# A change to a kernel

A Trainium2 kernel in Tile for eight cores. Each change is traced through the code before it is run; then its result is given, and at the end why.

## The inputs

From the reference program:

~~~python
kernel_name = 'mk_adj_resnorm_d1_adj_r2_d9d0b1'
_drawn_inputs = setup_float32
def setup_float32(seed: int=0):
    np.random.seed(seed)
    _w = jnp.asarray
    def _rec_inputs():
        import jax
        import jax.numpy as jnp
        _gk = jax.random.key(0)
        x = -0.0005207 + 1.001 * jax.random.normal(jax.random.fold_in(_gk, 1), (8192, 128), jnp.float32)
        _a = jax.random.bernoulli(jax.random.fold_in(_gk, 2), 0.000488281, (8192, 8192))
        _a = jnp.logical_or(_a, jnp.swapaxes(_a, -1, -2))
        _a = jnp.logical_or(_a, jnp.eye(8192, dtype=bool))
        _af = _a.astype(jnp.float32)
        adj = _af
        return (x, adj)
    x, adj = _rec_inputs()
    def _L0_gnn_setup():
        import jax, jax.numpy as jnp
        import numpy as np
        NEG_INF = -9000000000000000.0
        NEG_SLOPE = 0.2
        key = jax.random.key(0)
        k1, k2, k3, k4 = jax.random.split(key, 4)
        N, d_in, d_out = (4096, 128, 128)
        x = jax.random.normal(k1, (N, d_in), dtype=jnp.float32)
        adj = jax.random.randint(k2, (N, N), 0, 2).astype(jnp.float32)
        W = jax.random.normal(k3, (d_in, d_out), dtype=jnp.float32) * (1.0 / np.sqrt(d_in))
        a = jax.random.normal(k4, (2 * d_out,), dtype=jnp.float32) * (1.0 / np.sqrt(2 * d_out))
        return {'x': x, 'adj': adj, 'W': W, 'a': a}
    _L0_gnn_all = _L0_gnn_setup()
    _L0_gnn_in = {k: v for k, v in _L0_gnn_all.items() if k in ('W', 'a')}
    del _L0_gnn_all
    return {'x': x, 'adj': adj, 'L0_gnn_W': _L0_gnn_in['W'], 'L0_gnn_a': _L0_gnn_in['a']}
def setup_float32(seed=0):
    import zlib
    import numpy as np
    out = dict(_drawn_inputs(seed))
    spreads = {}
    factors = {}
    for name, (base, spread) in spreads.items():
        noise = np.random.default_rng([zlib.crc32(name.encode()), seed]).standard_normal(out[name].shape)
        drawn = base * np.exp(spread * noise) if base else spread * noise
        out[name] = jnp.asarray(drawn.astype(out[name].dtype))
    for name, factor in factors.items():
        out[name] = (out[name] * factor).astype(out[name].dtype)
    return out
def setup_inputs():
    return {k: jnp.asarray(v).astype(jnp.bfloat16) for k, v in setup_float32(0).items()}
~~~

## The kernel

This version passes the check below.

~~~python
from concourse import bass, mybir
BF = mybir.dt.bfloat16
F32 = mybir.dt.float32
Alu = mybir.AluOpType
Act = mybir.ActivationFunctionType
AX = mybir.AxisListType
N = 8192
D = 128
R = 1024
NT = N // 128
RT = R // 128
G = 32
def input_shard_spec():
    return {"adj": (("core_a", "core_b", "hbm"), None)}
def kernel(tc, ins, outs):
    nc = tc.nc
    x, adj, W, a = ins["x"], ins["adj"], ins["L0_gnn_W"], ins["L0_gnn_a"]
    out = outs[0]
    pid = nc.sync.partition_id()
    with (
        tc.sbuf_pool(name="const", bufs=1) as cp,
        tc.sbuf_pool(name="adjp", bufs=4) as ap_,
        tc.sbuf_pool(name="work", bufs=3) as wp,
    ):
        w_sb = cp.tile([128, D], BF, name="w_sb")
        a_sb = cp.tile([128, 2, D], BF, name="a_sb")
        nc.scalar.dma_start(out=w_sb[:], in_=W[:, :])
        nc.scalar.dma_start(out=a_sb[:], in_=a[:].rearrange("(o k d) -> o k d", o=1, k=2).to_broadcast([128, 2, D]))
        x_own = cp.tile([128, RT, D], BF, name="x_own")
        nc.sync.dma_start(out=x_own[:], in_=x[bass.ds(pid * R, R), :].rearrange("(p t) d -> p t d", t=RT))
        XC = 4
        x_all = []
        for c in range(XC):
            xt = cp.tile([128, G // XC, 2, D], BF, name=f"x_all{c}")
            rows = N // XC
            nc.sync.dma_start(
                out=xt[:],
                in_=x[c * rows:(c + 1) * rows, :].rearrange("(g p e) d -> p g e d", p=128, e=2),
            )
            x_all.append(xt)
        adjd = cp.tile([128, RT], BF, name="adjd")
        flat = adj[:, :].flatten()
        nc.sync.dma_start(
            out=adjd[:],
            in_=flat[bass.ds(pid * R, R, N + 1)].rearrange("(p t) -> p t", t=RT),
        )
        ident_f = cp.tile([128, 128], F32, name="ident_f")
        nc.gpsimd.memset(ident_f[:], 1.0)
        nc.gpsimd.affine_select(out=ident_f[:], in_=ident_f[:], pattern=[[-1, 128]], compare_op=Alu.is_equal,
                                fill=0.0, base=0, channel_multiplier=1)
        ident = cp.tile([128, 128], BF, name="ident")
        nc.vector.tensor_copy(ident[:], ident_f[:])
        ones2 = cp.tile([2, 128], F32, name="ones2")
        nc.vector.memset(ones2[:], 1.0)
        rec = cp.tile([128, D + 1], F32, name="rec")
        nc.vector.tensor_copy(rec[:, 0:D - 1], ident_f[:, 0:D - 1])
        nc.vector.tensor_scalar(rec[:, D - 1:D], ident_f[:, D - 1:D], 1.0, None, Alu.subtract)
        nc.vector.tensor_copy(rec[:, D:D + 1], ident_f[:, D - 1:D])
        prod = cp.tile([128, 2, D], F32, name="prod")
        wa = cp.tile([128, 2], F32, name="wa")
        for k in range(2):
            nc.vector.tensor_tensor(prod[:, k, :], a_sb[:, k, :], w_sb[:], Alu.mult)
        nc.vector.tensor_reduce(out=wa[:], in_=prod[:], axis=AX.X, op=Alu.add)
        wa4 = cp.tile([128, 4], BF, name="wa4")
        wlo = cp.tile([128, 2], F32, name="wlo")
        nc.vector.tensor_copy(wa4[:, 0:2], wa[:])
        nc.vector.tensor_tensor(wlo[:], wa[:], wa4[:, 0:2], Alu.subtract)
        nc.vector.tensor_copy(wa4[:, 2:4], wlo[:])
        wsb = cp.tile([128, 2, 128], BF, name="wsb")
        for k in range(2):
            nc.vector.tensor_scalar(wsb[:, k, :], ident_f[:], 0.0, wa4[:, 2 * k:2 * k + 1], Alu.mult, Alu.add)
        wmean = cp.tile([128, 1], F32, name="wmean")
        nc.vector.tensor_reduce(out=wmean[:], in_=w_sb[:], axis=AX.X, op=Alu.add)
        nc.vector.tensor_scalar(wmean[:], wmean[:], -1.0 / D, None, Alu.mult)
        wc = cp.tile([128, D], BF, name="wc")
        nc.vector.tensor_scalar(wc[:], w_sb[:], wmean[:], None, Alu.add)
        xT = cp.tile([128, NT + RT, 128], BF, name="xT")
        tcol = cp.tile([128, NT], F32, name="tcol")
        scol = cp.tile([128, RT, 2], F32, name="scol")
        rb = cp.tile([128, R], BF, name="rb")
        b_col = cp.tile([128, NT], F32, name="b_col")
        c_col = cp.tile([128, NT], F32, name="c_col")
        mx = cp.tile([128, 2], F32, name="mx")
        tm = cp.tile([128, 4], F32, name="tm")
        dfix = cp.tile([128, RT], F32, name="dfix")
        cown = cp.tile([128, RT], F32, name="cown")
        def xtile(n):
            if n >= NT:
                return x_own[:, n - NT, :]
            g, e = n // 2, n % 2
            return x_all[g // (G // XC)][:, g % (G // XC), e, :]
        with tc.psum_pool(name="ph", bufs=1) as php:
            sc = php.tile([128, NT + RT, 4], F32, name="sc")
            order = list(range(NT, NT + RT)) + list(range(NT))
            for blk in range((NT + RT) // 8):
                pt = php.tile([128, 8, 128], BF, name="pt", bufs=2)
                ids = order[blk * 8:blk * 8 + 8]
                for k, n in enumerate(ids):
                    nc.tensor.transpose(pt[:, k, :], xtile(n), ident[:])
                dst = xT[:, ids[0]:ids[0] + 8, :]
                if blk % 2 == 0:
                    nc.vector.tensor_copy(dst, pt[:])
                else:
                    nc.scalar.copy(dst, pt[:])
                for n in ids:
                    nc.tensor.matmul(sc[:, n, :], xT[:, n, :], wa4[:], start=True, stop=True)
            sbc = php.tile([128, R], F32, name="sbc")
            for h in range(2):
                for k in range(2):
                    nc.tensor.matmul(sbc[:, h * 512:(h + 1) * 512], wsb[:, k, :],
                                     xT[:, NT + h * 4:NT + h * 4 + 4, :].rearrange("p t j -> p (t j)"),
                                     start=k == 0, stop=k == 1)
            sc_sb = cp.tile([128, NT + RT, 4], F32, name="sc_sb")
            nc.vector.tensor_copy(sc_sb[:], sc[:])
            nc.vector.tensor_tensor(tcol[:], sc_sb[:, 0:NT, 1], sc_sb[:, 0:NT, 3], Alu.add)
            nc.vector.tensor_tensor(scol[:], sc_sb[:, NT:NT + RT, 0:2], sc_sb[:, NT:NT + RT, 2:4], Alu.add)
            nc.vector.tensor_reduce(out=mx[:, 0:1], in_=tcol[:], axis=AX.X, op=Alu.max)
            nc.vector.tensor_reduce(out=mx[:, 1:2], in_=tcol[:], axis=AX.X, op=Alu.min)
            nc.vector.tensor_scalar(mx[:, 1:2], mx[:, 1:2], -1.0, None, Alu.mult)
            mt = php.tile([2, 128], F32, name="mt")
            nc.tensor.transpose(mt[:], mx[:], ident_f[:])
            m2 = cp.tile([2, 1], F32, name="m2")
            nc.vector.tensor_reduce(out=m2[:], in_=mt[:], axis=AX.X, op=Alu.max)
            m2d = cp.tile([2, 2], F32, name="m2d")
            nc.vector.tensor_scalar(m2d[:], ident_f[0:2, 0:2], m2[:], None, Alu.mult)
            mb = php.tile([128, 2], F32, name="mb")
            nc.tensor.matmul(mb[:], ones2[:], m2d[:], start=True, stop=True)
            nc.vector.tensor_copy(tm[:, 0:2], mb[:])
            nc.vector.tensor_scalar(tm[:, 2:3], tm[:, 0:1], -0.8, None, Alu.mult)
            nc.vector.tensor_scalar(tm[:, 3:4], tm[:, 0:1], -0.2, None, Alu.mult)
            nc.scalar.activation(b_col[:], tcol[:], Act.Exp, bias=tm[:, 2:3], scale=0.8)
            nc.scalar.activation(c_col[:], tcol[:], Act.Exp, bias=tm[:, 3:4], scale=0.2)
            sr = cp.tile([128, R], F32, name="sr")
            nc.vector.tensor_scalar(sr[:], sbc[:], tm[:, 0:1], 0.0, Alu.add, Alu.max)
            nc.scalar.activation(rb[:], sr[:], Act.Exp, scale=-0.8)
            so = cp.tile([128, RT], F32, name="so")
            nc.vector.tensor_scalar(so[:], scol[:, :, 0], tm[:, 0:1], 0.0, Alu.add, Alu.max)
            ro = cp.tile([128, RT], F32, name="ro")
            bo = cp.tile([128, RT], F32, name="bo")
            nc.scalar.activation(ro[:], so[:], Act.Exp, scale=-0.8)
            nc.scalar.activation(bo[:], scol[:, :, 1], Act.Exp, bias=tm[:, 2:3], scale=0.8)
            nc.scalar.activation(cown[:], scol[:, :, 1], Act.Exp, bias=tm[:, 3:4], scale=0.2)
            nc.vector.tensor_tensor(bo[:], bo[:], ro[:], Alu.max)
            nod = cp.tile([128, RT], F32, name="nod")
            nc.vector.tensor_scalar(nod[:], adjd[:], 0.0, None, Alu.is_le)
            nc.vector.tensor_tensor(dfix[:], bo[:], nod[:], Alu.mult)
        xw = cp.tile([128, NT + RT, D], BF, name="xw")
        nc.vector.tensor_copy(xw[:, 0:NT, D - 1], c_col[:])
        nc.vector.tensor_copy(xw[:, NT:NT + RT, D - 1], cown[:])
        y_all = cp.tile([128, RT, D], BF, name="y_all")
        every = cp.tile([128, 8, RT, D], BF, name="every")
        with tc.psum_pool(name="pm", bufs=1) as pmp:
            zT = pmp.tile([128, R], F32, name="zT")
            def make_xw(blk):
                pw = pmp.tile([128, 4, D], F32, name="pw", bufs=2)
                for k in range(4):
                    n = blk * 4 + k
                    nc.tensor.matmul(pw[:, k, :], xT[:, n, :], wc[:], start=True, stop=True)
                for k in range(4):
                    n = blk * 4 + k
                    sc_ap = c_col[:, n:n + 1] if n < NT else cown[:, n - NT:n - NT + 1]
                    nc.scalar.activation(xw[:, n, 0:D - 1], pw[:, k, 0:D - 1], Act.Copy, scale=sc_ap)
            dg = cp.tile([128, RT, 128], BF, name="dg")
            JC = 1024
            adj_v = adj[:, :].rearrange("(p t) j -> p t j", t=RT)
            at = None
            for g in range(G):
                if g % (JC // 256) == 0:
                    at = ap_.tile([128, RT, JC], BF, name="at")
                    c = g // (JC // 256)
                    nc.sync.dma_start(out=at[:], in_=adj_v[:, :, c * JC:(c + 1) * JC])
                j0 = (g % (JC // 256)) * 256
                if g % 2 == 0:
                    make_xw(g // 2)
                pt = pmp.tile([128, 2, RT, 128], BF, name="pta", bufs=2)
                for e in range(2):
                    for t in range(RT):
                        nc.tensor.transpose(pt[:, e, t, :], at[:, t, j0 + e:j0 + 256:2], ident[:])
                gt = wp.tile([128, 2, R], BF, name="gt")
                for e in range(2):
                    nc.vector.tensor_scalar(gt[:, e, :], rb[:], b_col[:, 2 * g + e:2 * g + e + 1], None, Alu.max)
                pT = wp.tile([128, 2, R], BF, name="pT")
                nc.vector.tensor_tensor(pT[:].rearrange("p e r -> p (e r)"),
                                        pt[:].rearrange("p e t r -> p (e t r)"),
                                        gt[:].rearrange("p e r -> p (e r)"), Alu.mult)
                for e in range(2):
                    for h in range(2):
                        nc.tensor.matmul(zT[:, h * 512:(h + 1) * 512], xw[:, 2 * g + e, :],
                                         pT[:, e, h * 512:(h + 1) * 512],
                                         start=(g == 0 and e == 0), stop=(g == G - 1 and e == 1))
                if g == 2:
                    for b in range(2):
                        make_xw(NT // 4 + b)
                    for t in range(RT):
                        nc.vector.tensor_scalar(dg[:, t, :], ident[:], dfix[:, t:t + 1], None, Alu.mult)
                        nc.tensor.matmul(zT[:, t * 128:(t + 1) * 128], xw[:, NT + t, :], dg[:, t, :],
                                         start=False, stop=False, skip_group_check=True)
            zs = cp.tile([128, R], F32, name="zs")
            nc.scalar.copy(zs[:, 0:512], zT[:, 0:512])
            nc.vector.tensor_copy(zs[:, 512:1024], zT[:, 512:1024])
            v = cp.tile([128, RT, D], F32, name="v")
            st = cp.tile([128, RT, 6], F32, name="st")
            ag = cp.tile([128, RT, 2], F32, name="ag")
            rs = cp.tile([128, RT], F32, name="rs")
            for t in range(RT):
                ph = pmp.tile([128, D + 1], F32, name="pw", bufs=2)
                nc.tensor.matmul(ph[:], zs[:, t * 128:(t + 1) * 128], rec[:], start=True, stop=True)
                nc.vector.reciprocal(rs[:, t:t + 1], ph[:, D:D + 1])
                nc.vector.scalar_tensor_tensor(v[:, t, :], ph[:, 0:D], rs[:, t:t + 1], x_own[:, t, :], Alu.mult, Alu.add)
                nc.vector.bn_stats(st[:, t, :], v[:, t, :])
                nc.vector.bn_aggr(ag[:, t, :], st[:, t, :])
            eps = cp.tile([128, 1], F32, name="eps")
            nc.vector.memset(eps[:], 1e-5)
            rstd = cp.tile([128, RT], F32, name="rstd")
            nc.scalar.activation(rstd[:], ag[:, :, 1], Act.Sqrt, bias=eps[:])
            nc.vector.reciprocal(rstd[:], rstd[:])
            for t in range(RT):
                nc.vector.tensor_scalar(y_all[:, t, :], v[:, t, :], ag[:, t, 0:1], rstd[:, t:t + 1], Alu.subtract, Alu.mult)
        with tc.collective(replica_groups=[list(range(8))], shared_outs=[every[:]], sems=1) as cc:
            (recv,) = cc.sems
            inc = cc.remote_dma_broadcast_einops(
                every[:].rearrange("p r t d -> p r (t d)"), y_all[:].rearrange("p t d -> p (t d)"),
                remote_sem=recv, repeat="R p f -> S p R f")
            cc.wait_inc(recv, inc, acquire=[every[:]])
        nc.sync.dma_start(out=out[:, :].rearrange("(r p t) d -> p r t d", r=8, p=128), in_=every[:])
~~~

## The check

Each version is built for the chip and then run in the instruction-level simulator with its race detector on. The run must end, and the outputs must be finite and agree with the reference within bounds. A version can fail by a data race, a semaphore race, a deadlock, NaN or inf, wrong values, a read of memory that it has not written, or a refusal by the build. The simulator fills memory that was never written with NaN and refuses most reads of bytes that still belong to an earlier tile. Tile gives a tile its slot at its first write; tiles of one tag take their slots in the order in which the code first writes them, while other ready work may be reordered; a deadlock over slots is found when the kernel is built.

## Change 1, to the kernel above

~~~diff
--- before.py
+++ after.py
@@ -16,18 +16,13 @@
     nc = tc.nc
     x, adj, W, a = ins["x"], ins["adj"], ins["L0_gnn_W"], ins["L0_gnn_a"]
     out = outs[0]
-    pid = nc.sync.partition_id()
     with (
         tc.sbuf_pool(name="const", bufs=1) as cp,
-        tc.sbuf_pool(name="adjp", bufs=4) as ap_,
+        tc.sbuf_pool(name="adjp", bufs=3) as ap_,
         tc.sbuf_pool(name="work", bufs=3) as wp,
     ):
         w_sb = cp.tile([128, D], BF, name="w_sb")
         a_sb = cp.tile([128, 2, D], BF, name="a_sb")
-        nc.scalar.dma_start(out=w_sb[:], in_=W[:, :])
-        nc.scalar.dma_start(out=a_sb[:], in_=a[:].rearrange("(o k d) -> o k d", o=1, k=2).to_broadcast([128, 2, D]))
-        x_own = cp.tile([128, RT, D], BF, name="x_own")
-        nc.sync.dma_start(out=x_own[:], in_=x[bass.ds(pid * R, R), :].rearrange("(p t) d -> p t d", t=RT))
         XC = 4
         x_all = []
         for c in range(XC):
@@ -38,12 +33,29 @@
                 in_=x[c * rows:(c + 1) * rows, :].rearrange("(g p e) d -> p g e d", p=128, e=2),
             )
             x_all.append(xt)
+        nc.scalar.dma_start(out=w_sb[:], in_=W[:, :])
+        nc.scalar.dma_start(out=a_sb[:], in_=a[:].rearrange("(o k d) -> o k d", o=1, k=2).to_broadcast([128, 2, D]))
+        pid = nc.gpsimd.partition_id()
+        x_own = cp.tile([128, RT, D], BF, name="x_own")
+        nc.gpsimd.dma_start(out=x_own[:], in_=x[bass.ds(pid * R, R), :].rearrange("(p t) d -> p t d", t=RT))
         adjd = cp.tile([128, RT], BF, name="adjd")
         flat = adj[:, :].flatten()
-        nc.sync.dma_start(
+        nc.gpsimd.dma_start(
             out=adjd[:],
             in_=flat[bass.ds(pid * R, R, N + 1)].rearrange("(p t) -> p t", t=RT),
         )
+        JC = 1024
+        CP = JC // 256
+        adj_v = adj[:, :].rearrange("(p t) j -> p t j", t=RT)
+        adj_t = []
+        def load_adj(c):
+            at = ap_.tile([128, RT, JC], BF, name="at")
+            nc.sync.dma_start(out=at[:], in_=adj_v[:, :, c * JC:(c + 1) * JC])
+            adj_t.append(at)
+        zero = cp.tile([128, 512], BF, name="zero")
+        nc.vector.memset(zero[:], 0.0)
+        eps = cp.tile([128, 1], F32, name="eps")
+        nc.vector.memset(eps[:], 1e-5)
         ident_f = cp.tile([128, 128], F32, name="ident_f")
         nc.gpsimd.memset(ident_f[:], 1.0)
         nc.gpsimd.affine_select(out=ident_f[:], in_=ident_f[:], pattern=[[-1, 128]], compare_op=Alu.is_equal,
@@ -52,10 +64,12 @@
         nc.vector.tensor_copy(ident[:], ident_f[:])
         ones2 = cp.tile([2, 128], F32, name="ones2")
         nc.vector.memset(ones2[:], 1.0)
+        every = cp.tile([128, 8, RT, D], BF, name="every")
+        nc.gpsimd.memset(every[:], 0.0)
         rec = cp.tile([128, D + 1], F32, name="rec")
-        nc.vector.tensor_copy(rec[:, 0:D - 1], ident_f[:, 0:D - 1])
-        nc.vector.tensor_scalar(rec[:, D - 1:D], ident_f[:, D - 1:D], 1.0, None, Alu.subtract)
-        nc.vector.tensor_copy(rec[:, D:D + 1], ident_f[:, D - 1:D])
+        nc.gpsimd.tensor_copy(rec[:, 0:D - 1], ident_f[:, 0:D - 1])
+        nc.gpsimd.tensor_scalar(rec[:, D - 1:D], ident_f[:, D - 1:D], 1.0, None, Alu.subtract)
+        nc.gpsimd.tensor_copy(rec[:, D:D + 1], ident_f[:, D - 1:D])
         prod = cp.tile([128, 2, D], F32, name="prod")
         wa = cp.tile([128, 2], F32, name="wa")
         for k in range(2):
@@ -68,22 +82,23 @@
         nc.vector.tensor_copy(wa4[:, 2:4], wlo[:])
         wsb = cp.tile([128, 2, 128], BF, name="wsb")
         for k in range(2):
-            nc.vector.tensor_scalar(wsb[:, k, :], ident_f[:], 0.0, wa4[:, 2 * k:2 * k + 1], Alu.mult, Alu.add)
+            nc.vector.tensor_scalar(wsb[:, k, :], zero[:, 0:128], wa4[:, 2 * k:2 * k + 1], None, Alu.add)
         wmean = cp.tile([128, 1], F32, name="wmean")
         nc.vector.tensor_reduce(out=wmean[:], in_=w_sb[:], axis=AX.X, op=Alu.add)
         nc.vector.tensor_scalar(wmean[:], wmean[:], -1.0 / D, None, Alu.mult)
         wc = cp.tile([128, D], BF, name="wc")
         nc.vector.tensor_scalar(wc[:], w_sb[:], wmean[:], None, Alu.add)
         xT = cp.tile([128, NT + RT, 128], BF, name="xT")
+        xw = cp.tile([128, NT + RT, D], BF, name="xw")
+        nc.gpsimd.memset(xw[:, :, D - 1:D], 1.0)
         tcol = cp.tile([128, NT], F32, name="tcol")
         scol = cp.tile([128, RT, 2], F32, name="scol")
-        rb = cp.tile([128, R], BF, name="rb")
+        rb = cp.tile([128, 2, 512], BF, name="rb")
         b_col = cp.tile([128, NT], F32, name="b_col")
         c_col = cp.tile([128, NT], F32, name="c_col")
         mx = cp.tile([128, 2], F32, name="mx")
         tm = cp.tile([128, 4], F32, name="tm")
         dfix = cp.tile([128, RT], F32, name="dfix")
-        cown = cp.tile([128, RT], F32, name="cown")
         def xtile(n):
             if n >= NT:
                 return x_own[:, n - NT, :]
@@ -91,135 +106,164 @@
             return x_all[g // (G // XC)][:, g % (G // XC), e, :]
         with tc.psum_pool(name="ph", bufs=1) as php:
             sc = php.tile([128, NT + RT, 4], F32, name="sc")
-            order = list(range(NT, NT + RT)) + list(range(NT))
-            for blk in range((NT + RT) // 8):
+            sbc = php.tile([128, 2, 512], F32, name="sbc")
+            for k in range(10):
+                nc.tensor.matmul(sbc[:, k % 2, :], zero[:, 0:128], zero[:], start=True, stop=True)
+            order = list(range(NT)) + list(range(NT, NT + RT))
+            NB = (NT + RT) // 8
+            def stage_t(blk):
                 pt = php.tile([128, 8, 128], BF, name="pt", bufs=2)
-                ids = order[blk * 8:blk * 8 + 8]
-                for k, n in enumerate(ids):
-                    nc.tensor.transpose(pt[:, k, :], xtile(n), ident[:])
-                dst = xT[:, ids[0]:ids[0] + 8, :]
-                if blk % 2 == 0:
-                    nc.vector.tensor_copy(dst, pt[:])
+                for k in range(8):
+                    nc.tensor.transpose(pt[:, k, :], xtile(blk * 8 + k), ident[:])
+                if blk % 3 == 2:
+                    nc.scalar.copy(xT[:, blk * 8:blk * 8 + 8, :], pt[:])
                 else:
-                    nc.scalar.copy(dst, pt[:])
-                for n in ids:
+                    nc.vector.tensor_copy(xT[:, blk * 8:blk * 8 + 8, :], pt[:])
+            def stage_s(blk):
+                for k in range(8):
+                    n = blk * 8 + k
                     nc.tensor.matmul(sc[:, n, :], xT[:, n, :], wa4[:], start=True, stop=True)
-            sbc = php.tile([128, R], F32, name="sbc")
+            def stage_w(hb):
+                pw = php.tile([128, 4, D], F32, name="pw", bufs=2)
+                for k in range(4):
+                    nc.tensor.matmul(pw[:, k, :], xT[:, hb * 4 + k, :], wc[:], start=True, stop=True)
+                if hb % 3 == 2:
+                    nc.vector.tensor_copy(xw[:, hb * 4:hb * 4 + 4, 0:D - 1], pw[:, :, 0:D - 1])
+                else:
+                    nc.scalar.copy(xw[:, hb * 4:hb * 4 + 4, 0:D - 1], pw[:, :, 0:D - 1])
+            for blk in range(NB):
+                stage_t(blk)
+                if blk == 0:
+                    load_adj(0)
+                if blk >= 1:
+                    stage_s(blk - 1)
+                if blk >= 3:
+                    stage_w(blk - 3)
+            stage_s(NB - 1)
             for h in range(2):
                 for k in range(2):
-                    nc.tensor.matmul(sbc[:, h * 512:(h + 1) * 512], wsb[:, k, :],
-                                     xT[:, NT + h * 4:NT + h * 4 + 4, :].rearrange("p t j -> p (t j)"),
+                    nc.tensor.matmul(sbc[:, h, :], wsb[:, k, :], xT[:, NT:NT + RT, h * 64:(h + 1) * 64],
                                      start=k == 0, stop=k == 1)
             sc_sb = cp.tile([128, NT + RT, 4], F32, name="sc_sb")
             nc.vector.tensor_copy(sc_sb[:], sc[:])
             nc.vector.tensor_tensor(tcol[:], sc_sb[:, 0:NT, 1], sc_sb[:, 0:NT, 3], Alu.add)
-            nc.vector.tensor_tensor(scol[:], sc_sb[:, NT:NT + RT, 0:2], sc_sb[:, NT:NT + RT, 2:4], Alu.add)
             nc.vector.tensor_reduce(out=mx[:, 0:1], in_=tcol[:], axis=AX.X, op=Alu.max)
-            nc.vector.tensor_reduce(out=mx[:, 1:2], in_=tcol[:], axis=AX.X, op=Alu.min)
-            nc.vector.tensor_scalar(mx[:, 1:2], mx[:, 1:2], -1.0, None, Alu.mult)
-            mt = php.tile([2, 128], F32, name="mt")
-            nc.tensor.transpose(mt[:], mx[:], ident_f[:])
+            nc.vector.tensor_reduce(out=mx[:, 1:2], in_=tcol[:], axis=AX.X, op=Alu.min, negate=True)
+            mm = php.tile([128, 256], F32, name="mm")
+            nc.tensor.transpose(mm[0:2, 0:128], mx[:], ident_f[:])
             m2 = cp.tile([2, 1], F32, name="m2")
-            nc.vector.tensor_reduce(out=m2[:], in_=mt[:], axis=AX.X, op=Alu.max)
+            nc.vector.tensor_reduce(out=m2[:], in_=mm[0:2, 0:128], axis=AX.X, op=Alu.max)
             m2d = cp.tile([2, 2], F32, name="m2d")
             nc.vector.tensor_scalar(m2d[:], ident_f[0:2, 0:2], m2[:], None, Alu.mult)
-            mb = php.tile([128, 2], F32, name="mb")
-            nc.tensor.matmul(mb[:], ones2[:], m2d[:], start=True, stop=True)
-            nc.vector.tensor_copy(tm[:, 0:2], mb[:])
-            nc.vector.tensor_scalar(tm[:, 2:3], tm[:, 0:1], -0.8, None, Alu.mult)
-            nc.vector.tensor_scalar(tm[:, 3:4], tm[:, 0:1], -0.2, None, Alu.mult)
+            nc.tensor.matmul(mm[:, 128:130], ones2[:], m2d[:], start=True, stop=True)
+            nc.vector.tensor_scalar(tm[:, 2:3], mm[:, 128:129], -0.8, None, Alu.mult)
+            nc.vector.tensor_scalar(tm[:, 3:4], mm[:, 128:129], -0.2, None, Alu.mult)
+            nc.vector.tensor_copy(tm[:, 0:2], mm[:, 128:130])
             nc.scalar.activation(b_col[:], tcol[:], Act.Exp, bias=tm[:, 2:3], scale=0.8)
+            for h in range(2):
+                nc.scalar.activation(rb[:, h, :], sbc[:, h, :], Act.Exp, bias=tm[:, 2:3], scale=-0.8)
+                nc.vector.tensor_scalar(rb[:, h, :], rb[:, h, :], 1.0, None, Alu.min)
             nc.scalar.activation(c_col[:], tcol[:], Act.Exp, bias=tm[:, 3:4], scale=0.2)
-            sr = cp.tile([128, R], F32, name="sr")
-            nc.vector.tensor_scalar(sr[:], sbc[:], tm[:, 0:1], 0.0, Alu.add, Alu.max)
-            nc.scalar.activation(rb[:], sr[:], Act.Exp, scale=-0.8)
-            so = cp.tile([128, RT], F32, name="so")
-            nc.vector.tensor_scalar(so[:], scol[:, :, 0], tm[:, 0:1], 0.0, Alu.add, Alu.max)
-            ro = cp.tile([128, RT], F32, name="ro")
-            bo = cp.tile([128, RT], F32, name="bo")
-            nc.scalar.activation(ro[:], so[:], Act.Exp, scale=-0.8)
-            nc.scalar.activation(bo[:], scol[:, :, 1], Act.Exp, bias=tm[:, 2:3], scale=0.8)
-            nc.scalar.activation(cown[:], scol[:, :, 1], Act.Exp, bias=tm[:, 3:4], scale=0.2)
-            nc.vector.tensor_tensor(bo[:], bo[:], ro[:], Alu.max)
-            nod = cp.tile([128, RT], F32, name="nod")
-            nc.vector.tensor_scalar(nod[:], adjd[:], 0.0, None, Alu.is_le)
-            nc.vector.tensor_tensor(dfix[:], bo[:], nod[:], Alu.mult)
-        xw = cp.tile([128, NT + RT, D], BF, name="xw")
-        nc.vector.tensor_copy(xw[:, 0:NT, D - 1], c_col[:])
-        nc.vector.tensor_copy(xw[:, NT:NT + RT, D - 1], cown[:])
+            for hb in range((NB - 3), 2 * NB):
+                stage_w(hb)
+        nc.vector.tensor_tensor(scol[:], sc_sb[:, NT:NT + RT, 0:2], sc_sb[:, NT:NT + RT, 2:4], Alu.add)
+        ro = cp.tile([128, RT], F32, name="ro")
+        bo = cp.tile([128, RT], F32, name="bo")
+        cown = cp.tile([128, RT], F32, name="cown")
+        nc.scalar.activation(ro[:], scol[:, :, 0], Act.Exp, bias=tm[:, 2:3], scale=-0.8)
+        nc.scalar.activation(bo[:], scol[:, :, 1], Act.Exp, bias=tm[:, 2:3], scale=0.8)
+        nc.scalar.activation(cown[:], scol[:, :, 1], Act.Exp, bias=tm[:, 3:4], scale=0.2)
+        nc.vector.tensor_scalar(ro[:], ro[:], 1.0, None, Alu.min)
+        nc.vector.tensor_tensor(bo[:], bo[:], ro[:], Alu.max)
+        nc.vector.tensor_tensor(bo[:], bo[:], cown[:], Alu.mult)
+        nod = cp.tile([128, RT], F32, name="nod")
+        nc.vector.tensor_scalar(nod[:], adjd[:], 0.0, None, Alu.is_le)
+        nc.vector.tensor_tensor(dfix[:], bo[:], nod[:], Alu.mult)
         y_all = cp.tile([128, RT, D], BF, name="y_all")
-        every = cp.tile([128, 8, RT, D], BF, name="every")
-        with tc.psum_pool(name="pm", bufs=1) as pmp:
-            zT = pmp.tile([128, R], F32, name="zT")
-            def make_xw(blk):
-                pw = pmp.tile([128, 4, D], F32, name="pw", bufs=2)
-                for k in range(4):
-                    n = blk * 4 + k
-                    nc.tensor.matmul(pw[:, k, :], xT[:, n, :], wc[:], start=True, stop=True)
-                for k in range(4):
-                    n = blk * 4 + k
-                    sc_ap = c_col[:, n:n + 1] if n < NT else cown[:, n - NT:n - NT + 1]
-                    nc.scalar.activation(xw[:, n, 0:D - 1], pw[:, k, 0:D - 1], Act.Copy, scale=sc_ap)
-            dg = cp.tile([128, RT, 128], BF, name="dg")
-            JC = 1024
-            adj_v = adj[:, :].rearrange("(p t) j -> p t j", t=RT)
-            at = None
-            for g in range(G):
-                if g % (JC // 256) == 0:
-                    at = ap_.tile([128, RT, JC], BF, name="at")
-                    c = g // (JC // 256)
-                    nc.sync.dma_start(out=at[:], in_=adj_v[:, :, c * JC:(c + 1) * JC])
-                j0 = (g % (JC // 256)) * 256
-                if g % 2 == 0:
-                    make_xw(g // 2)
-                pt = pmp.tile([128, 2, RT, 128], BF, name="pta", bufs=2)
+        dg = cp.tile([128, RT, 128], BF, name="dg")
+        POOL_PAIRS = {g for g in range(2, G - 4) if g % 8 in (2, 5, 7)}
+        with tc.psum_pool(name="pm", bufs=1, reuse_waits="tile") as pmp:
+            pts, pTs = {}, {}
+            def stage_tr(g):
+                if g % CP == 0 and g > 0:
+                    load_adj(g // CP)
+                at = adj_t[g // CP]
+                j0 = (g % CP) * 256
+                pt = pmp.tile([128, 2, 2, RT, 64], BF, name="pta", bufs=3)
                 for e in range(2):
                     for t in range(RT):
-                        nc.tensor.transpose(pt[:, e, t, :], at[:, t, j0 + e:j0 + 256:2], ident[:])
-                gt = wp.tile([128, 2, R], BF, name="gt")
+                        for h in range(2):
+                            q = slice(h * 64, (h + 1) * 64)
+                            nc.tensor.transpose(pt[:, h, e, t, :], at[q, t, j0 + e:j0 + 256:2], ident[q, q])
+                pts[g] = pt
+            def stage_ew(g):
+                gt = wp.tile([128, 2, 2, 512], BF, name="gt", bufs=4)
                 for e in range(2):
-                    nc.vector.tensor_scalar(gt[:, e, :], rb[:], b_col[:, 2 * g + e:2 * g + e + 1], None, Alu.max)
-                pT = wp.tile([128, 2, R], BF, name="pT")
-                nc.vector.tensor_tensor(pT[:].rearrange("p e r -> p (e r)"),
-                                        pt[:].rearrange("p e t r -> p (e t r)"),
-                                        gt[:].rearrange("p e r -> p (e r)"), Alu.mult)
+                    n = 2 * g + e
+                    nc.vector.tensor_scalar(gt[:, :, e, :], rb[:], b_col[:, n:n + 1], c_col[:, n:n + 1], Alu.max, Alu.mult)
+                pT = wp.tile([128, 2, 2, 512], BF, name="pT", bufs=6)
+                f = lambda ap: ap.rearrange("p h e r -> p (h e r)")
+                pin = pts[g][:].rearrange("p h e t q -> p (h e t q)")
+                if g in POOL_PAIRS:
+                    av = wp.tile([128, 2048], BF, name="av", bufs=2)
+                    nc.scalar.copy(av[:], pin)
+                    nc.gpsimd.tensor_tensor(f(pT[:]), av[:], f(gt[:]), Alu.mult)
+                else:
+                    nc.vector.tensor_tensor(f(pT[:]), pin, f(gt[:]), Alu.mult)
+                pTs[g] = pT
+            zT = pmp.tile([128, 2, 512], F32, name="zT")
+            done = []
+            def stage_mm(g):
                 for e in range(2):
                     for h in range(2):
-                        nc.tensor.matmul(zT[:, h * 512:(h + 1) * 512], xw[:, 2 * g + e, :],
-                                         pT[:, e, h * 512:(h + 1) * 512],
-                                         start=(g == 0 and e == 0), stop=(g == G - 1 and e == 1))
-                if g == 2:
-                    for b in range(2):
-                        make_xw(NT // 4 + b)
+                        nc.tensor.matmul(zT[:, h, :], xw[:, 2 * g + e, :], pTs[g][:, h, e, :],
+                                         start=(not done and e == 0), stop=(len(done) == G - 1 and e == 1))
+                done.append(g)
+                if len(done) == 6:
                     for t in range(RT):
-                        nc.vector.tensor_scalar(dg[:, t, :], ident[:], dfix[:, t:t + 1], None, Alu.mult)
-                        nc.tensor.matmul(zT[:, t * 128:(t + 1) * 128], xw[:, NT + t, :], dg[:, t, :],
+                        nc.scalar.activation(dg[:, t, :], ident[:], Act.Copy, scale=dfix[:, t:t + 1])
+                        nc.tensor.matmul(zT[:, :, t * 64:(t + 1) * 64], xw[:, NT + t, :],
+                                         dg[:, t, :].rearrange("p (h q) -> p h q", h=2),
                                          start=False, stop=False, skip_group_check=True)
-            zs = cp.tile([128, R], F32, name="zs")
-            nc.scalar.copy(zs[:, 0:512], zT[:, 0:512])
-            nc.vector.tensor_copy(zs[:, 512:1024], zT[:, 512:1024])
+            sched = []
+            for b in range(G // 2 + 3):
+                for g in (2 * b, 2 * b + 1):
+                    if g < G:
+                        stage_tr(g)
+                        stage_ew(g)
+                for g in range(G):
+                    lag = 3 if g in POOL_PAIRS else 1
+                    if g // 2 + lag == b:
+                        stage_mm(g)
+            zs = cp.tile([128, 2, 512], F32, name="zs")
+            nc.scalar.copy(zs[:, 0, :], zT[:, 0, :])
+            nc.vector.tensor_copy(zs[:, 1, :], zT[:, 1, :])
             v = cp.tile([128, RT, D], F32, name="v")
             st = cp.tile([128, RT, 6], F32, name="st")
             ag = cp.tile([128, RT, 2], F32, name="ag")
             rs = cp.tile([128, RT], F32, name="rs")
-            for t in range(RT):
-                ph = pmp.tile([128, D + 1], F32, name="pw", bufs=2)
-                nc.tensor.matmul(ph[:], zs[:, t * 128:(t + 1) * 128], rec[:], start=True, stop=True)
-                nc.vector.reciprocal(rs[:, t:t + 1], ph[:, D:D + 1])
-                nc.vector.scalar_tensor_tensor(v[:, t, :], ph[:, 0:D], rs[:, t:t + 1], x_own[:, t, :], Alu.mult, Alu.add)
-                nc.vector.bn_stats(st[:, t, :], v[:, t, :])
-                nc.vector.bn_aggr(ag[:, t, :], st[:, t, :])
-            eps = cp.tile([128, 1], F32, name="eps")
-            nc.vector.memset(eps[:], 1e-5)
             rstd = cp.tile([128, RT], F32, name="rstd")
-            nc.scalar.activation(rstd[:], ag[:, :, 1], Act.Sqrt, bias=eps[:])
-            nc.vector.reciprocal(rstd[:], rstd[:])
-            for t in range(RT):
-                nc.vector.tensor_scalar(y_all[:, t, :], v[:, t, :], ag[:, t, 0:1], rstd[:, t:t + 1], Alu.subtract, Alu.mult)
-        with tc.collective(replica_groups=[list(range(8))], shared_outs=[every[:]], sems=1) as cc:
-            (recv,) = cc.sems
-            inc = cc.remote_dma_broadcast_einops(
-                every[:].rearrange("p r t d -> p r (t d)"), y_all[:].rearrange("p t d -> p (t d)"),
-                remote_sem=recv, repeat="R p f -> S p R f")
-            cc.wait_inc(recv, inc, acquire=[every[:]])
-        nc.sync.dma_start(out=out[:, :].rearrange("(r p t) d -> p r t d", r=8, p=128), in_=every[:])
+            PC = 2
+            for c in range(RT // PC):
+                ts_ = slice(c * PC, (c + 1) * PC)
+                for t in range(c * PC, (c + 1) * PC):
+                    ph = pmp.tile([128, D + 1], F32, name="pta", bufs=3)
+                    nc.tensor.matmul(ph[:], zs[:, :, t * 64:(t + 1) * 64], rec[:], start=True, stop=True)
+                    nc.vector.reciprocal(rs[:, t:t + 1], ph[:, D:D + 1])
+                    nc.vector.scalar_tensor_tensor(v[:, t, :], ph[:, 0:D], rs[:, t:t + 1], x_own[:, t, :], Alu.mult, Alu.add)
+                    nc.vector.bn_stats(st[:, t, :], v[:, t, :])
+                    nc.vector.bn_aggr(ag[:, t, :], st[:, t, :])
+                nc.scalar.activation(rstd[:, ts_], ag[:, ts_, 1], Act.Sqrt, bias=eps[:])
+                nc.vector.reciprocal(rstd[:, ts_], rstd[:, ts_])
+                for t in range(c * PC, (c + 1) * PC):
+                    nc.vector.tensor_scalar(y_all[:, t, :], v[:, t, :], ag[:, t, 0:1], rstd[:, t:t + 1], Alu.subtract, Alu.mult)
+        NP = RT // PC
+        out_v = out[:, :].rearrange("(r p t) d -> p r t d", r=8, p=128)
+        with tc.collective(replica_groups=[list(range(8))], shared_outs=[every[:]], sems=NP) as cc:
+            for c in range(NP):
+                ts_ = slice(c * PC, (c + 1) * PC)
+                inc = cc.remote_dma_broadcast_einops(
+                    every[:, :, ts_, :].rearrange("p r t d -> p r (t d)"), y_all[:, ts_, :].rearrange("p t d -> p (t d)"),
+                    remote_sem=cc.sems[c], repeat="R p f -> S p R f")
+                cc.wait_inc(cc.sems[c], inc, acquire=[every[:, :, ts_, :]])
+                nc.sync.dma_start(out=out_v[:, :, ts_, :], in_=every[:, :, ts_, :])
~~~

### Trace

1. Hunks in order.
- `pid`, `x_own` and `adjd` move to the gpsimd queue. `adjp` goes from 4 to 3 bufs.
- `load_adj`, `zero`, `eps` and an early `every` memset appear. `rec` moves to gpsimd.
- `wsb` is built from `zero`. `xw[:, :, 127]` is set to 1.0. `rb` becomes [128,2,512].
- The `ph` phase is restaged with `stage_t`, `stage_s` and `stage_w`, plus ten dummy matmuls. `mt` and `mb` merge into `mm`.
- The scale c moves from `xw` into `gt`. The clamp becomes a min after the Exp.
- The main loop is software-pipelined. `pta` has 3 bufs, transposes work on 64-partition halves, and some products go to gpsimd.
- `zT` is [128,2,512], and the diagonal matmul writes `zT[:, :, t * 64:(t + 1) * 64]`.
- The tail runs in four chunks, with four semaphores.

2. Loads. `adj` is sharded to 1024 rows, so element `pid*R + i*(N+1)` is row i, column pid*1024+i, the diagonal. `pid` comes from gpsimd and both DMAs that use it are on gpsimd. They are plain copies, legal on that queue.

3. SBUF space. The const pool is about 94 KB, `adjp` 3×16384 = 49152, and work is 4×4096 + 6×4096 + 2×4096 = 49152. That is about 192,500 bytes against roughly 212,992, so there is room.

4. PSUM space. `ph`: `sc` 1 bank, `sbc` 2, `pt` 2, `pw` 2, `mm` 1, total 8. `pm`: `pta` 2×8×64×2×2 = 4096 bytes, 2 banks × 3 = 6, plus `zT` 2, total 8. The tail tile named `pta` is 516 bytes and takes one of those slots.

5. Does each staged read find its bytes? `stage_t(8)` covers n = 64..71, which is `x_own`. `stage_s` runs on blocks 0 to 7 in the loop and 8 after it. `stage_w` runs on hb 0..5 for blk 3..8, then 6..17, together 18×4 = 72 tiles. `stage_w(5)` needs block 2, already copied. Column 127 of `xw` comes from the memset, columns 0..126 from `stage_w`. Nothing is left unwritten.

6. Values. The old weight was max(rb,b), with c in `xw`. Now `gt` is max(rb,b)·c, and `dfix` gains `cown`. The old `exp(-0.8*max(s+tmax,0))` equals min(exp(-0.8s-0.8tmax),1), which is the new form with `bias=tm[:, 2:3]`. The ones column gives the denominator. `negate=True` affects only row 1 of the maximum, and `tm[:, 1:2]` is read nowhere.

7. Index order. Output row p of tile t has h = p//64 and q = p%64. `sbc` takes `xT[:, NT:NT + RT, h * 64:...]` in order (t,q). `pt[:, h, e, t, :]` holds 64 values of q, and `pT[:, h, e, :]` is (t,q) again. `zs[:, :, t*64:(t+1)*64]` gives (h,q) = p. All agree.

8. Half transposes. For h=1 the operands are `at[64:128, ...]` and `ident[64:128, 64:128]`, K=64 and N=64, both starting at partition 64. Could row tiles 0 and 64 write one bank together? The Trainium skill's PSUM page says such writes collide and leaves their synchronization to software. One h block is 2×8×64×2 = 2048 bytes, exactly a bank, so `pt[:, 0]` and `pt[:, 1]` lie in different banks. The outermost h settles it.

9. Slots of `pT`, 6 bufs. The pool set is g%8 in {2,5,7}, from 2 to 27. Before new writes in trip b the live tiles are both of b-1, plus pool tiles of b-2 and b-3. At b=4 these are 6, 7, 5 and 2. The new 8 and 9 make 6, which fits. At b=1, tiles 0,1 and 2,3 make 4. At b=15 the live ones are 28, 29 and 27, plus 30 and 31, which is 5. For its slot `pta` g waits only on a `stage_ew` that comes earlier in the code, and `adjp` tile 3 at g=12 waits on g=0..3. No cycle appears.

10. Accumulation flags. `stage_mm(0)` runs first, at b=1; with `done` empty, e=0 starts both banks. The last call, at b=16, is g=31, with `len(done)` 31. Every g is covered. The sixth completed call inserts the diagonal terms with `start=False` into bits already set.

11. The diagonal output. `zT[:, :, t * 64:(t + 1) * 64]` has shape [128,2,64]. Its h step is 512 fp32 = 2048 bytes. For t=0 the bytes are 0..255 of the first bank and 0..255 of the second; for t=7 they are 1792..2047 of each. Is one matmul allowed to do that? The Trainium skill's PSUM page states that a single trn2 matmul instruction can target only one bank. Only 128 columns are written, so a count limit of 512 is met, but the bank rule is not. The replaced line, `zT[:, t * 128:(t + 1) * 128]`, stayed within one bank. This is a direct breach on every schedule.

12. Shapes of other matmuls. `sbc[:, h, :]` is [128,512] while its moving operand is [128,8,64]. Counts match, ranks do not; the removed line flattened its operand. The printed lines do not show whether the builder compares ranks. A smaller suspicion of the same kind.

13. Engines. gpsimd reads only `av` and `gt`, both in SBUF. `nc.vector.tensor_tensor` has one PSUM input, `pin`. `tensor_scalar` on `gt` has two fp32 pointer scalars, which share a dtype as required. `mm[:, 128:130]` is written after `m2` has read columns 0..127, through `m2d`.

14. The collective. `every[:, :, ts_, :]` is a disjoint slice per chunk, each with its own `cc.sems[c]`. The output DMA follows `wait_inc` with `acquire` on that slice. The early memset of `every` precedes the collective, which names `every` in `shared_outs`; how its ready signal is placed is not printed.

15. Weighing. Layout, slots, flags and values hold. What stands is the diagonal matmul with an output in two banks, certain on any schedule and met at build. The rank mismatch points the same way. If the build checks only the element count, the arithmetic would come out right. The forecast is a refusal, held with moderate confidence.

Verdict before the run: the build refuses it (chance of passing: 45 in 100).

### Result

The version was refused by the build.

~~~text
AssertionError: matmul: the stationary operand (lhsT) lowers to [[1024, 128], [512, 2], [1, 64]], which must be a [K, M] pattern with exactly one free dimension (got 3 dims including the partition dim); slice or rearrange lhsT so its free dims merge (the compiler back end: "RHS AP can only have one free dimension")
~~~

## Trying a fix

The message refuses a stationary operand that lowers to `[[1024, 128], [512, 2], [1, 64]]`. The only printed one of that form is `zs[:, :, t * 64:(t + 1) * 64]` in the tail matmul. Change 1 made `zs` `[128, 2, 512]` in fp32, so a row is 1024 elements, the h step is 512 and each half supplies 64 columns. The old slice `zs[:, t * 128:(t + 1) * 128]` was one run. At step 512, two runs of 64 cannot merge. The repair here puts the 128 columns of tile t side by side, in the order (h, q) that `x_own` and the output rows need. The two copies out of `zT` already touch every element, so they can regroup it without another pass; splitting the matmul by h would change its output partitions. Every other printed `lhsT`, such as `xw[:, NT + t, :]` or `wsb[:, k, :]`, has one free dimension.

~~~diff
--- before.py
+++ after.py
@@ -236,7 +236,7 @@
                     if g // 2 + lag == b:
                         stage_mm(g)
-            zs = cp.tile([128, 2, 512], F32, name="zs")
-            nc.scalar.copy(zs[:, 0, :], zT[:, 0, :])
-            nc.vector.tensor_copy(zs[:, 1, :], zT[:, 1, :])
+            zs = cp.tile([128, RT, 128], F32, name="zs")
+            nc.scalar.copy(zs[:, :, 0:64], zT[:, 0, :].rearrange("p (t q) -> p t q", t=RT))
+            nc.vector.tensor_copy(zs[:, :, 64:128], zT[:, 1, :].rearrange("p (t q) -> p t q", t=RT))
             v = cp.tile([128, RT, D], F32, name="v")
             st = cp.tile([128, RT, 6], F32, name="st")
@@ -249,5 +249,5 @@
                 for t in range(c * PC, (c + 1) * PC):
                     ph = pmp.tile([128, D + 1], F32, name="pta", bufs=3)
-                    nc.tensor.matmul(ph[:], zs[:, :, t * 64:(t + 1) * 64], rec[:], start=True, stop=True)
+                    nc.tensor.matmul(ph[:], zs[:, t, :], rec[:], start=True, stop=True)
                     nc.vector.reciprocal(rs[:, t:t + 1], ph[:, D:D + 1])
                     nc.vector.scalar_tensor_tensor(v[:, t, :], ph[:, 0:D], rs[:, t:t + 1], x_own[:, t, :], Alu.mult, Alu.add)
~~~

`zs[:, t, :]` is one run of 128 elements, and position h*64+q holds column t*64+q of half h, so the rows keep their order. `zs` stays at 4096 bytes per partition and both copies keep their bank. The chief risk is the diagonal matmul of step 11, whose output names two banks. It comes earlier in the code and was not the line refused, but a later pass or the simulator may still object. The collective is also untested. Chance of passing: 64 in 100.

The patched version stopped with an error in the simulator.

~~~text
concourse.bass_interp.WorkerFailure: Worker process crashed during simulation: 1 (exit code 1), 2 (exit code 1), 3 (exit code 1), 4 (exit code 1), 5 (exit code 1), 6 (exit code 1), 7 (exit code 1), 8 (exit code 1)
(The other workers' errors are in this exception's `raised`, and on stderr.)
~~~

### A second try, on top of the first

The first fault is gone: the build now takes the kernel, and the stop comes in the simulator, where workers 1 to 8 exit with code 1. Their own errors are not printed, so the cause is likely, not shown. What remains is step 11's matmul, present in every core's program. Its output `zT[:, :, t * 64:(t + 1) * 64]` lies in a tile of `[128, 2, 512]` fp32, so the h step is 512 × 4 = 2048 bytes, a whole bank. Each of the eight instructions names 64 columns in both banks, while one trn2 matmul may target one. Change 1 set this off by replacing `zT[:, t * 128:(t + 1) * 128]`. The repair here issues one matmul per half, with the matching 64 columns of `dg`. Every other printed matmul output stays inside one bank.

~~~diff
--- before.py
+++ after.py
@@ -223,7 +223,8 @@
                     for t in range(RT):
                         nc.scalar.activation(dg[:, t, :], ident[:], Act.Copy, scale=dfix[:, t:t + 1])
-                        nc.tensor.matmul(zT[:, :, t * 64:(t + 1) * 64], xw[:, NT + t, :],
-                                         dg[:, t, :].rearrange("p (h q) -> p h q", h=2),
-                                         start=False, stop=False, skip_group_check=True)
+                        for h in range(2):
+                            nc.tensor.matmul(zT[:, h, t * 64:(t + 1) * 64], xw[:, NT + t, :],
+                                             dg[:, t, h * 64:(h + 1) * 64],
+                                             start=False, stop=False, skip_group_check=True)
             sched = []
             for b in range(G // 2 + 3):
~~~

Each diagonal matmul now writes 64 columns of one bank, whose written-bits the first `stage_mm` call set, so it accumulates. Columns h*64 to h*64+63 of `dg` match the order (h, q), and the sums are unchanged; sixteen instructions replace eight. The link to the crash is an inference from a cut message. A fault in the half transposes, the moved gpsimd loads or the four-part collective would remain, which holds the chance down. Chance of passing: 66 in 100.

The patched version passed the check.

The pass confirms that one matmul per half ends the simulator crash; the two runs differ only in that hunk. The workers' errors were not printed, so try 2's cause guessed at left-out lines, and no run shows how the simulator worded its objection. The patch cures both faults and keeps the change's schedule and its layout, except that of `zs`, at the price of sixteen diagonal matmuls for eight; the patched version was not run on a chip.

## Why change 1 failed

The rule on the stationary operand, a `[K, M]` pattern with exactly one free dimension, is given by the message. Before the change `zs[:, t * 128:(t + 1) * 128]` was one contiguous run and kept it.

The refusal hid a second fault, with a rule of its own: the Trainium skill's page "PSUM — Partial Sum Buffer" lets one trn2 matmul target a single bank. The old diagonal slice of 128 fp32 columns, 512 bytes, never crossed a bank boundary.

On a chip. The build refuses this version, so no program exists and nothing reaches a chip.

The trace in hindsight. The refusal was forecast, but for another cause. Step 11 was weighed as deciding it; the message names the stationary `zs` slice instead. Step 7 had `zs[:, :, t*64:(t+1)*64]` in hand but tested only its order.

Step 11's breach is real all the same: with `zs` mended the simulator still stopped, and it passed once the diagonal write was split. Step 15's "met at build" is false, since the build accepted that write.

Step 9 is false: "28, 29 and 27": 27%8 is 3, so the live pool tile is 26; the total of 5 stands.

Step 13 is false: "gpsimd reads only `av` and `gt`": it also reads `ident_f`, in SBUF, for `rec`.

Step 15's "Layout, slots, flags and values hold" is false for the layout: the layout of `zs` is what the build refused. Step 12's doubt is settled: the patched version keeps the [128,8,64] moving operand.

To carry over. When a re-layout turns a contiguous slice into a strided one, lower each matmul's lhsT to its step and count list and check that its free dims merge into one, and check that its output stays in one PSUM bank; matching element counts and index order show neither.
